# A change to a kernel

A Trainium2 kernel in raw Bass. Each change is traced through the code before it is run; then its result is given, and at the end why.

## The inputs

From the reference program:

~~~python
kernel_name = 'mk_vit_tower_d2_tok_img256_r4_cf2a62'
~~~

The reference program's inputs, by name, type and shape:

~~~text
x: float32 [4, 64, 64, 64]
L0_tok_qkv_w: float32 [192, 64]
L0_tok_qkv_b: float32 [192]
L0_tok_proj_w: float32 [64, 64]
L0_tok_proj_b: float32 [64]
L0_attn_W_qkv: float32 [192, 64]
L0_attn_W_proj: float32 [64, 64]
L0_attn_b_proj: float32 [64]
L0_attn_temperature: float32 [1]
L0_ffn_route_id: int32 [64]
L0_ffn_Wi: float32 [128, 64]
L0_ffn_bi: float32 [128]
L0_ffn_Wr: float32 [2, 16, 128, 128]
L0_ffn_br: float32 [2, 16, 128]
L0_ffn_Ws: float32 [2, 1, 128, 128]
L0_ffn_bs: float32 [2, 1, 128]
L0_ffn_Wo: float32 [64, 128]
L0_ffn_bo: float32 [64]
L1_attn_Wqkv: float32 [64, 192]
L1_attn_bqkv: float32 [192]
L1_ffn_weight: float32 [1, 8, 64, 64]
L1_ffn_proj_w: float32 [8, 64]
L1_ffn_proj_b: float32 [8]
L1_ffn_scale: float32 [1, 1, 64]
~~~

## The kernel

This version passes the check below. Parts that the changes do not touch are left out, as marked.

~~~python
from contextlib import ExitStack
import numpy as np
import concourse.bass as bass
from concourse import mybir
F32 = mybir.dt.float32
BF16 = mybir.dt.bfloat16
I32 = mybir.dt.int32
ALU = mybir.AluOpType
ACT = mybir.ActivationFunctionType
AX = mybir.AxisListType
P = 128
B, H, W, C = 4, 64, 64, 64
NH, HD = 8, 8
TOK = B * H * W
TILES = TOK // P
WIN = 8
QP = 4
NQ = QP * QP
HALF = 3
KS = QP + 2 * HALF
NKL = KS * KS
NKT = WIN * WIN
NC = W // QP
GUARD = 16
EDGES = GUARD + HALF * W
FLAT = B * H * W + 2 * EDGES
LEAD = 5
EDGE = (C - 1, 0)
HOT = (0, 1)
BIG = 1.0e9
TINY = 2.0 ** -126
HID, NEXP, NLAY = 128, 16, 2
NG = 8
EPS = 1e-5
ALPHA = 0.99
STRIPS = H // QP
def head_rows():
    r = np.arange(P)
    return r // 32, r % 32 // HD, r % HD
def key_order():
    order = []
    for first, n in ((3, QP), (7, 3), (0, 3)):
        order += [r * KS + first + k for r in range(KS) for k in range(n)]
    return order
def shape_tables():
# ... lines 46 to 50 left out
    _, use, d = head_rows()
# ... lines 52 to 80 left out
    t["edge"] = np.tile(edge.reshape(STRIPS, 2, 8, NKL)[:, :, :, order].reshape(STRIPS, 2, 8 * NKL), (B, 1, 1))
# ... lines 82 to 91 left out
    t["decay_q"] = np.tile((ALPHA ** (i + 1) / np.sqrt(C))[None, :], (P, 2)).astype(np.float32)
# ... lines 93 to 104 left out
def build(nc, a, out):
    ctx = ExitStack()
    with ctx:
        def sb(name, shape, dt=F32):
            return ctx.enter_context(nc.sbuf_tensor(name, shape, dt))
        def sem(name):
            return ctx.enter_context(nc.semaphore(name))
        bank = {n: ctx.enter_context(nc.psum_tensor("ps_" + n, [P, 512], F32)) for n in ("T", "J1", "AV", "OT")}
        double = [ctx.enter_context(nc.psum_tensor("ps_D%d" % n, [P, 1024], F32)) for n in range(2)]
# ... lines 114 to 169 left out
        PARTS = 96
# ... lines 171 to 173 left out
        k_d = nc.dram_tensor("k_d", (C, FLAT), F32, kind="Internal").ap()
        v_d = nc.dram_tensor("v_d", (FLAT, C), F32, kind="Internal").ap()
        q_d = nc.dram_tensor("q_d", (NSTRIP, P, P), F32, kind="Internal").ap()
# ... lines 177 to 190 left out
        def named(prefix, *names):
            return {n: sem(prefix + "_" + n) for n in names}
        def times(count, most=None):
            if isinstance(count, int):
                return max(min(count, most) if most else count, 0) + 1
            return count + 1
        s_settled = sem("settled")
        def settle(eng):
            eng.sem_inc(s_settled, 1)
        T1 = named("tok", "x_in", "xT_ps", "xT_sb", "qk_ps", "rope_mul", "rope", "k_ps", "k_sb", "v_ps", "v_sb", "max_ps", "max_done", "top_ps", "top_sb",
                   "scores", "exp_done", "av_done", "rec_done", "attn_out", "proj", "h_done")
        T2 = named("loc", "q_in", "k_in", "edge_in0", "edge_in1", "v_in0", "v_in1", "q_block", "k_patch", "max_ps", "max_done", "maxT", "negmax",
                   "scores", "exp_done", "av_done", "rec_done", "attn_out", "proj", "h_done")
        L = named("pre", "stats", "mv", "veps", "rstd", "xn", "xT_ps", "xT_sb", "kq_ps", "v_ps", "k_sb", "q_sb", "v_sb", "stored0", "stored1",
                  "padded", "biased")
        FF = named("ffn", "stats", "mv", "veps", "rstd", "xn", "xT_ps", "xT_sb", "w_in", "hid_ps", "hid_sb", "biased", "out_ps", "h_done")
        RT = named("ret", "stats", "mv", "veps", "rstd", "xn", "xT_ps", "xT_sb", "uv_ps", "ud", "v", "kd", "s_ps", "sd", "state", "out_ps", "h_done")
        BN = named("bin", "stats", "mv", "veps", "rstd", "xn", "xs", "g_ps", "gates", "x_ps", "xg", "x_in", "w_ps", "sign", "clip",
                   "y_part", "ysum", "y_ps", "ys", "y", "stored")
        CREDIT = 4
        def credited(count):
            return count + 1 + CREDIT
# ... lines 213 to 215 left out
        def top_half(ap):
            return ap.bitcast(BF16).rearrange("p (n e) -> p n e", e=2)[:, :, 1]
        s_loc, m_loc = [bank["S0"], bank["S1"]], [bank["J2"], bank["MX"]]
        def rows_of(x):
            return slice(C * x, C * (x + 1))
        def window(ab, p):
            w = 4 * ab + p
            return slice(w * NKT, (w + 1) * NKT)
        def inside(i):
            return i if not isinstance(i, int) or 0 <= i < NSTRIP else None
        def staggered(eng, strips):
            for j in range(8):
                strips(j, j % 2)
            with eng.Fori(8, NSTRIP - 2, 2) as j:
                strips(j, 0)
                strips(j + 1, 1)
            for j in range(NSTRIP - 2, NSTRIP + 7):
                strips(j, j % 2)
        def ring(n, par):
            return double[(n + par) % 2]
        def unit(k, par):
            return ring(k - 1 if k < 6 else k, par)
        def strips_ahead(eng, front, strip):
            front()
            strip(0, 0)
            strip(0, 1)
            full = (NSTRIP - LEAD - 1) // 2
            with eng.Fori(1, full) as j:
                strip(j, 0)
                strip(j, 1)
            for j in range(full, NSTRIP // 2):
                strip(j, 0)
                strip(j, 1)
        def ahead(j, par):
            i = j * 2 + par
            m = i + LEAD
            return m if not isinstance(i, int) or m < NSTRIP else None
        def made(j, par):
            i = j * 2 + par
            return min(i + LEAD + 1, NSTRIP) if isinstance(i, int) else i + LEAD + 1
        def pairs(eng, part, end=1):
            part(0, 0)
            part(0, 1)
            with eng.Fori(1, NT // 2 - end) as j:
                part(j, 0)
                part(j, 1)
            for j in range(NT // 2 - end, NT // 2):
                part(j, 0)
                part(j, 1)
        def after(j, par):
            return (j, 1) if par == 0 else (j + 1, 0)
        def before(j, par):
            return (j, 0) if par == 1 else (j - 1, 1)
        NT = TOK // 512
        NS = TOK // 256
        def value_rows(i, group):
            first, n = ((0, QP), (1, 3), (NC - 1, 3))[group]
            src = v_d[bass.ds(i * (QP * W) + GUARD + first, NC), :]
            return bass.AP(src.tensor, src.offset, [[W * C, KS], [NC * C, n], [1, NC * C]])
        def value_keys(par, group):
            at, n = ((0, QP), (QP * KS, 3), (7 * KS, 3))[group]
            return v_patch[at:at + KS * n, par, :, :].rearrange("k a c -> k (a c)")
        block = ctx.enter_context(nc.Block())
        @block.sync
        def _(sp):
# ... lines 281 to 293 left out
            def x_in(i):
                sp.wait_ge(T1["xT_ps"], times(i))
                sp.dma_start(xin[:, :, :], x_v[:, bass.ds(i * 4, 4), :]).then_inc(T1["x_in"], 16)
# ... lines 297 to 323 left out
            def stored(pair, par):
                sp.wait_ge(L["stored%d" % par], times((pair + 1) * 48))
            def keys_in(i):
                sp.wait_ge(T2["k_patch"], times(i * 2))
                settle(sp)
                for x in range(2):
                    sp.dma_start(key_st[rows_of(x), :], k_d[:, bass.ds(i * (QP * W) + GUARD - 8 + 8 * x, KS * W + 8)]).then_inc(T2["k_in"], 16)
                sp.wait_ge(T2["q_block"], times(i))
                settle(sp)
                sp.dma_start(q_st[:, :], q_d[bass.ds(i, 1), :, :].rearrange("a r n -> (a r) n")).then_inc(T2["q_in"], 16)
            def edge_in(i, par):
                sp.wait_ge(T2["scores"], credited((i - 1) * 2))
                settle(sp)
                sp.dma_start(key_rows[EDGE[0]:C + EDGE[1] + 1, par, :], a["edge"][bass.ds(i, 1), :, :].rearrange("a x n -> (a x) n")).then_inc(T2["edge_in%d" % par], 16)
            def front():
                store_rows(0, 0)
                store_rows(1, 1)
                sp.wait_ge(L["padded"], times(16 * 4))
                stored(0, 0)
                stored(0, 1)
                keys_in(0)
                store_rows(2, 0)
            def strip(j, par):
                i = j * 2 + par
                flat = isinstance(i, int)
                edge_in(i, par)
                if not flat or i + 2 < NS:
                    stored(j + 1, par)
                if not flat or i + 1 < NS:
                    keys_in(i + 1)
                if not flat or i + 3 < NS:
                    store_rows(i + 3, 1 - par)
# ... lines 356 to 358 left out
            def weights_in(i):
                sp.wait_ge(FF["hid_sb"], times(i * 3))
                settle(sp)
                e = sp.value_load(route_x[0:1, bass.ds(i, 1)], min_val=0, max_val=NEXP)
                sp.dma_start(w_exp[:, :, :], experts[:, :, bass.ds(e, 1), :].rearrange("p l a n -> p l (a n)")).then_inc(FF["w_in"], 16)
            def store(i):
                sp.wait_ge(BN["y"], times(i + 1))
                settle(sp)
                sp.dma_start(o_v[:, bass.ds(i * 2, 2), :], yo[:, :, :]).then_inc(BN["stored"], 16)
            def spread_in(g, par):
                sp.wait_ge(BN["xg"], times(g + 1))
                sp.wait_ge(BN["w_ps"], times((g - 1) * 8))
                for part in range(3):
                    for n in range(4):
                        sp.dma_start(x_parts[par][32 * part:32 * (part + 1), 1024 * n:1024 * (n + 1)], xg[32 * n:32 * (n + 1), :]).then_inc(BN["x_in"], 16)
            def strips(j, par):
                if not isinstance(j, int) or j < NS:
                    weights_in(j)
                p, g = inside(j - 7), inside(j - 4)
                if p is not None:
                    store(p)
                if g is not None:
                    spread_in(g, par)
# ... lines 382 to 386 left out
        def _(gp):
# ... lines 388 to 411 left out
            def patches(buf):
                v = buf[:, :]
                near = bass.AP(v.tensor, v.offset + 8, [list(v.ap[0]), [1, 8], [NC, QP * KS]])
                far = bass.AP(v.tensor, v.offset + 9, [list(v.ap[0]), [1, 8], [NC - 2, 2], [W, KS], [NC, 3]])
                return near, far
            def inv_std(name, q, i):
                _, _, veps, rstd = ln_sb[name]
                gp.wait_ge(q["veps"], times(i + 1))
                gp.tensor_tensor(rstd[:, :], veps[:, :], minus_half[:, 0:veps.shape[1]], ALU.pow).then_inc(q["rstd"], 1)
            def norm_and_bias(m):
                inv_std("pre", L, m)
                bias_rows(m)
            def bias_rows(m):
                gp.wait_ge(L["xn"], times((m + 1) * 2))
                settle(gp)
                gp.tensor_tensor(h[:, bass.ds(m * 2, 2), :], h[:, bass.ds(m * 2, 2), :],
                                 bias2[:, :].rearrange("p (a c) -> p a c", a=1).broadcast_to((P, 2, C)), ALU.add).then_inc(L["biased"], 1)
            def strip_patches(i, par):
                gp.wait_ge(T2["q_in"], times((i + 1) * 16))
                gp.wait_ge(T2["scores"], credited((i - 1) * 2))
                settle(gp)
                gp.tensor_tensor(q_block[:, par, :].rearrange("c (p h q) -> c p h q", h=NH, q=NQ),
# ... lines 434 to 442 left out
            def front():
                for m in range(LEAD + 1):
                    norm_and_bias(m)
                gp.wait_ge(T1["scores"], times(NT * 2))
                strip_patches(0, 0)
                strip_patches(1, 1)
            def strip(j, par):
                i = j * 2 + par
                m = made(j, par)
                nxt = not isinstance(i, int) or i + 2 < NS
                if not isinstance(m, int) or m < NS:
                    inv_std("pre", L, m)
                if nxt:
                    strip_patches(i + 2, par)
                if not isinstance(m, int) or m < NS:
                    bias_rows(m)
# ... lines 459 to 478 left out
        def _(pe):
            def turn(src, width, n, q, k):
                settle(pe)
                for t in range(n):
                    mm = pe.transpose(bank["T"][0:width, t * P:(t + 1) * P], src(t), ident[:, :])
                mm.then_inc(q[k], 1)
            pe.sem_inc(T2["scores"], CREDIT)
            pe.sem_inc(T2["av_done"], CREDIT)
            for stage in (FF, RT, BN):
# ... lines 488 to 493 left out
            def tok_turn(i):
                pe.wait_ge(T1["x_in"], times((i + 1) * 16))
                pe.wait_ge(T1["rope_mul"], times((i - 1) * 2 + 1))
                pe.wait_ge(T1["v_sb"], times(i * 4))
                turn(lambda t: xin[:, t, :], C, 4, T1, "xT_ps")
            def tok_qk(i):
                pe.wait_ge(T1["xT_sb"], times(i + 1))
                pe.wait_ge(T1["rope_mul"], times(i * 2))
                pe.wait_ge(T1["k_sb"], times(i * 2))
                settle(pe)
                pe.matmul(bank["T"][:, :], w_qk[:, :], xT[:, :], start=True, stop=True)
                pe.matmul(bank["J1"][:, :], w_qk_swap[:, :], xT[:, :], start=True, stop=True).then_inc(T1["qk_ps"], 1)
            def tok_keys(i, par):
                pe.wait_ge(T1["rope"], times(i + 1))
                settle(pe)
                pe.matmul(bank["J1"][:, :], key_shift[:, :], rot[:, par, :], start=True, stop=True).then_inc(T1["k_ps"], 1)
            def tok_v(i):
                pe.wait_ge(T1["rope_mul"], times(i * 2 + 1))
                settle(pe)
                for p in range(4):
                    for ab in range(2):
                        mm = pe.matmul(bank["T"][C * ab:C * (ab + 1), p * C:(p + 1) * C], xT[0:C, window(ab, p)], w_v1[0:C, :], start=True, stop=True)
                mm.then_inc(T1["v_ps"], 1)
# ... lines 517 to 530 left out
            def tok_top(i):
                pe.wait_ge(T1["max_done"], times((i + 1) * 4))
                settle(pe)
                pe.transpose(s_tok[3][:, 0:P], top1[:, :, :].rearrange("q j n -> q (j n)"), ident[:, :]).then_inc(T1["top_ps"], 1)
            def tok_scores(i, par):
                pe.wait_ge(T1["top_sb"], times(i + 1))
                settle(pe)
                for g in range(2):
                    for p in range(4):
                        for e in range(2):
# ... lines 541 to 546 left out
                            for j in (2 * g, 2 * g + 1):
                                r = slice(32 * j, 32 * (j + 1))
                                for ab in range(2):
                                    m = slice(C * ab, C * (ab + 1))
                                    mm = pe.matmul(s_tok[j][m, at], k_tok[par][r, e, window(ab, p)], rot[r, par, window(ab, p)], start=False, stop=True)
                    mm.then_inc(T1["scores"], 1)
            def tok_values(i, par):
                pe.wait_ge(T1["exp_done"], times(i * 4 + 4))
# ... lines 555 to 568 left out
            def tok_project(i):
                pe.wait_ge(T1["attn_out"], times(i + 1))
                pe.wait_ge(T1["h_done"], times(i))
                settle(pe)
                for y in range(4):
                    for y2 in range(2):
                        for ab in range(2):
                            at = 32 * (2 * y2 + ab)
                            mm = pe.matmul(bank["OT"][at:at + 32, y * C:(y + 1) * C], aT1[:, 32 * (2 * y + y2):32 * (2 * y + y2 + 1)],
                                           w_p1_rows[:, ab, :], start=True, stop=True)
                mm.then_inc(T1["proj"], 1)
# ... lines 580 to 607 left out
            def pre_turn(m):
                pe.wait_ge(L["xn"], times((m + 1) * 2))
                pe.wait_ge(L["xT_sb"], times(m))
                settle(pe)
                for t in range(2):
                    mm = pe.transpose(bank["T"][0:C, 256 + t * P:256 + (t + 1) * P], xn[:, t, :], ident[:, :])
                mm.then_inc(L["xT_ps"], 1)
            def pre_values(m, par):
                pe.wait_ge(L["xT_sb"], times(m + 1))
                pe.wait_ge(L["v_sb"], times(m))
                settle(pe)
                for t in range(2):
                    mm = pe.matmul(bank["OT"][:, 256 + t * C:256 + (t + 1) * C], xnp[:, par, :].rearrange("c (n t) -> c t n", t=2)[:, t, :], w_v2[:, :], start=True, stop=True)
                mm.then_inc(L["v_ps"], 1)
            def pre_keys(m, par, added):
                pe.wait_ge(L["k_sb"], times(m))
                pe.wait_ge(L["q_sb"], times(m))
                pe.wait_ge(T2["h_done"], times(added))
                settle(pe)
                pe.matmul(bank["J1"][:, 256:512], w_kq2[:, :], xnp[:, par, :], start=True, stop=True).then_inc(L["kq_ps"], 1)
            def peak(j, par, g):
                i = j * 2 + par
                if g == 0:
                    pe.wait_ge(T2["q_block"], times(i + 1))
                    pe.wait_ge(T2["k_patch"], times((i + 1) * 2))
                    pe.wait_ge(T2["edge_in%d" % par], times((j + 1) * 16))
                pe.wait_ge(T2["max_done"], times(i * 4 + 2 * g))
                settle(pe)
                n = 4 * NKL
                for x in range(2):
                    pe.matmul(m_loc[x][:, 0:n], top_half(q_rows[rows_of(x), :]), top_half(key_rows[rows_of(x), par, g * n:(g + 1) * n]), start=True, stop=False)
                for u in range(4):
                    for x in range(2):
                        at = 4 * g + u
                        mm = pe.matmul(m_loc[x][:, u * NKL:(u + 1) * NKL], top_half(q_block[rows_of(x), par, at * P:(at + 1) * P]),
                                       top_half(key_patch[rows_of(x), par, at * NKL:(at + 1) * NKL]), start=False, stop=u == 3)
                mm.then_inc(T2["max_ps"], 1)
            def turn_maxima(i, turned):
                pe.wait_ge(L["xT_sb"], times(turned))
                pe.wait_ge(T2["max_done"], times((i + 1) * 4))
                pe.wait_ge(T2["negmax"], times(i))
                pe.transpose(bank["T"][:, 0:P], m_sb[:, :], ident[:, :]).then_inc(T2["maxT"], 1)
            def scores(j, par, g):
                i = j * 2 + par
                if g == 0:
                    pe.wait_ge(T2["negmax"], times(i + 1))
                pe.wait_ge(T2["exp_done"], times(i * 4 + 2 * g))
                settle(pe)
                for u in range(4):
                    for x in range(2):
                        at = 4 * g + u
                        pe.matmul(s_loc[x][0:NKL, u * P:(u + 1) * P], top_half(key_rows[rows_of(x), par, at * NKL:(at + 1) * NKL]), mT[rows_of(x), par, :],
                                  start=True, stop=False)
                    for x in range(2):
                        at = 4 * g + u
                        mm = pe.matmul(s_loc[x][0:NKL, u * P:(u + 1) * P], key_patch[rows_of(x), par, at * NKL:(at + 1) * NKL],
                                       q_block[rows_of(x), par, at * P:(at + 1) * P], start=False, stop=True)
                mm.then_inc(T2["scores"], 1)
            def values(j, par, g):
                i = j * 2 + par
                if g == 0:
                    pe.wait_ge(T2["v_in%d" % par], times((j + 1) * 48))
                    pe.wait_ge(T2["attn_out"], times(i))
                    pe.wait_ge(L["v_sb"], times(made(j, par)))
                pe.wait_ge(T2["exp_done"], times(i * 4 + 2 * g + 2))
                settle(pe)
                sums = bank["OT"][:, 0:P].rearrange("m (r p c) -> m p r c", r=QP, c=QP)
                attn = bank["AV"][:, :].rearrange("m (a r p c) -> m p a r c", a=4, r=QP, c=QP)
                for hd in range(4):
                    for x in range(2):
                        for e in range(2):
                            m = slice(32 * (2 * x + e), 32 * (2 * x + e + 1))
                            at = prob1[0:NKL, 2 * g + x, :].rearrange("k (p h r c) -> k h p r c", p=4, h=NH, r=QP)[:, 4 * e + hd, :, :, :]
                            pe.matmul(sums[m, 4 * g:4 * g + 4, :, :], ones_h[0:NKL, hd, :], at, start=hd == 0, stop=hd == 3)
                for u in range(4):
                    for x in range(2):
                        for e in range(2):
                            m = slice(32 * (2 * x + e), 32 * (2 * x + e + 1))
                            at = prob1[0:NKL, 2 * g + x, u * P + C * e:u * P + C * (e + 1)].rearrange("k (a r c) -> k a r c", a=4, r=QP)
                            mm = pe.matmul(attn[m, 4 * g + u, :, :, :], v_patch[:, par, 8 * x + 4 * g + u, 32 * e:32 * (e + 1)], at, start=True, stop=True)
                mm.then_inc(T2["av_done"], 1)
            def project(i, taken):
                pe.wait_ge(L["k_sb"], times(taken))
                pe.wait_ge(L["q_sb"], times(taken))
                pe.wait_ge(T2["attn_out"], times(i + 1))
                pe.wait_ge(T2["h_done"], times(i))
                settle(pe)
                for t in range(2):
                    for a4 in range(4):
                        for r in (2 * t, 2 * t + 1):
                            for x in range(2):
                                at = C * (r % 2) + 32 * x
                                mm = pe.matmul(bank["J1"][at:at + 32, t * C:(t + 1) * C], aT1[rows_of(x), a4 * P + 32 * r:a4 * P + 32 * (r + 1)],
                                               w_p2[rows_of(x), a4, :], start=a4 == 0, stop=a4 == 3)
                mm.then_inc(T2["proj"], 1)
            def front():
                for m in range(LEAD):
                    pre_turn(m)
                    pre_values(m, m % 2)
                    pre_keys(m, m % 2, 0)
                peak(0, 0, 0)
                peak(0, 0, 1)
                turn_maxima(0, LEAD)
            def strip(j, par):
                i = j * 2 + par
                m = ahead(j, par)
                first, last = isinstance(i, int) and i == 0, isinstance(i, int) and i == NS - 1
                scores(j, par, 0)
                if not last:
                    peak(*after(j, par), 0)
                if m is not None:
                    pre_turn(m)
                if not first:
                    project(i - 1, min(i + LEAD, NS) if isinstance(i, int) else i + LEAD)
                if m is not None:
                    pre_values(m, 1 - par)
                scores(j, par, 1)
                if not last:
                    peak(*after(j, par), 1)
                values(j, par, 0)
                if m is not None:
                    pre_keys(m, 1 - par, i)
                if not last:
                    turn_maxima(i + 1, made(j, par))
                values(j, par, 1)
            strips_ahead(pe, front, strip)
            project(NS - 1, NS)
            pe.matmul(bank["AV"][:, C:C + P], w_qT[:, :], w_kT[:, :], start=True, stop=True).then_inc(s_qk, 1)
            def strips(j, par):
                f, r, g, n, q, p = (inside(j - k) for k in (1, 2, 4, 5, 6, 7))
                turns = min(max(j, 0), NSTRIP + 3) if isinstance(j, int) else j
                def weights(k, half, d):
                    settle(pe)
                    for oh in range(2):
                        for a in range(2):
                            at = (2 * (k % 2) + a) * 4 + k // 2
                            mm = pe.matmul(d[:, a * 512 + oh * 256:a * 512 + (oh + 1) * 256], w_parts[:, at, oh, :, :].rearrange("r i o -> r (i o)"),
                                           x_parts[half][:, at * 256:(at + 1) * 256], start=True, stop=True)
                    mm.then_inc(BN["w_ps"], 1)
                def signed(q, k):
                    if k == 1:
                        pe.wait_ge(BN["clip"], times(q + 1))
                    else:
                        pe.wait_ge(BN["sign"], times(q * 7 + (k if k else 1)))
                def reduce(q, pair):
                    if pair == 0:
                        signed(q, 0)
                    signed(q, 2 * pair + 1)
                    settle(pe)
                    for k in (2 * pair, 2 * pair + 1):
                        for cg in range(4):
                            mm = pe.matmul(bank["AV"][32 * cg:32 * (cg + 1), 0:256], lane_sum[:, int(k == 1), :], sgn[:, k % 4, cg * 256:(cg + 1) * 256],
                                           start=k == 0, stop=k == 7)
                    mm.then_inc(BN["y_part"], 1)
                if q is not None:
                    if isinstance(q, int) and q == 0:
                        pe.wait_ge(BN["xg"], times(2))
                    else:
                        signed(q - 1, 7)
                    weights(1, par, unit(1, par))
                if p is not None:
                    reduce(p, 3)
                if f is not None or g is not None:
                    if f is not None:
                        pe.wait_ge(FF["xn"], times((f + 1) * 2))
                    if g is not None:
                        pe.wait_ge(BN["xn"], times((g + 1) * 2))
                        pe.wait_ge(BN["gates"], times(g))
                    if p is not None:
                        pe.wait_ge(BN["ys"], times(p))
                    pe.wait_ge(FF["xT_sb"], times(j - 1))
                    settle(pe)
                    for t in range(2):
                        mm = pe.transpose(bank["T"][:, t * P:(t + 1) * P], xn_fg[:, t, :], ident[:, :])
                    mm.then_inc(FF["xT_ps"], 1)
                if q is not None:
                    signed(q, 0)
                    weights(2, par, unit(2, par))
                if q is not None:
                    signed(q, 1)
                    weights(3, par, unit(3, par))
                if f is not None or g is not None:
                    pe.wait_ge(FF["xT_sb"], times(turns))
                    if f is not None:
                        pe.wait_ge(FF["h_done"], times(f))
                    if g is not None:
                        pe.wait_ge(BN["xs"], times(g + 1))
                    settle(pe)
                    if f is not None:
                        pe.matmul(bank["J1"][:, 0:256], w_i[0:C, :], xfgT[0:C, :], start=True, stop=True).then_inc(FF["hid_ps"], 1)
                    if g is not None:
                        pe.matmul(bank["T"][:, 0:256], w_gate[C:P, :], xfgT[C:P, :], start=True, stop=True).then_inc(BN["g_ps"], 1)
                if q is not None:
                    pe.wait_ge(BN["ysum"], times(q))
                    reduce(q, 0)
                if r is not None:
                    pe.wait_ge(RT["xn"], times((r + 1) * 2))
                    pe.wait_ge(RT["h_done"], times(r))
                    settle(pe)
                    for t in range(2):
                        mm = pe.transpose(bank["OT"][:, t * P:(t + 1) * P], xn_r[:, t, :], ident[:, :])
                    mm.then_inc(RT["xT_ps"], 1)
# ... lines 810 to 897 left out
        def _(act):
# ... lines 899 to 901 left out
            def tok_turned(i):
                act.wait_ge(T1["xT_ps"], times(i + 1))
                act.activation(xT[0:C, :].rearrange("c (n r w) -> c n r w", n=8, r=WIN),
                               bank["T"][0:C, :].rearrange("c (r n w) -> c n r w", n=8, r=WIN), ACT.Copy).then_inc(T1["xT_sb"], 1)
            def tok_keys(i, par):
                act.wait_ge(T1["k_ps"], times(i + 1))
                for e in range(2):
                    act.activation(k_tok[par][:, e, :], bank["J1"][:, :], ACT.Copy, scale=head_row[:, e:e + 1]).then_inc(T1["k_sb"], 1)
            def tok_v(i, par):
                act.wait_ge(T1["v_ps"], times(i + 1))
                act.wait_ge(T1["av_done"], times(i - 1))
                for ab in range(2):
                    for e in range(2):
                        m = slice(C * ab, C * (ab + 1))
                        at = HD * (2 * e + ab)
                        act.activation(v_tok[par][m, :, 4 * e:4 * e + 4, at:at + HD],
                                       bank["T"][m, 0:256].rearrange("k (p h d) -> k p h d", p=4, d=HD)[:, :, 4 * e:4 * e + 4, :], ACT.Copy).then_inc(T1["v_sb"], 1)
            def tok(j, par):
                i = j * 2 + par
                last = isinstance(i, int)
                act.wait_ge(T1["top_ps"], times(i + 1))
                act.activation(top1_T[:, :], s_tok[3][:, 0:P], ACT.Copy, scale=-1.0).then_inc(T1["top_sb"], 1)
                act.wait_ge(T1["av_done"], times(i))
                for n in range(4):
                    act.wait_ge(T1["scores"], times(i * 2 + n // 2 + 1))
                    act.activation(prob1[:, n, :], s_tok[n][:, :], ACT.Exp).then_inc(T1["exp_done"], 1)
                if not last or i + 1 < NT:
                    tok_keys(i + 1, 1 - par)
                    tok_v(i + 1, 1 - par)
                if not last or i + 2 < NT:
                    tok_turned(i + 2)
            tok_turned(0)
            tok_keys(0, 0)
            tok_v(0, 0)
            tok_turned(1)
            pairs(act, tok)
            act.wait_ge(s_later, 16 * NLATER)
            act.wait_ge(s_const, NCONST)
            def pre_turned(m, par):
                act.wait_ge(L["xT_ps"], times(m + 1))
                act.wait_ge(L["kq_ps"], times(m - 1))
                act.activation(xnp[0:C, par, :].rearrange("c (r b q) -> c r b q", r=QP, b=QP),
                               bank["T"][0:C, 256:512].rearrange("c (r q b) -> c r b q", r=QP, b=QP), ACT.Copy).then_inc(L["xT_sb"], 1)
            def pre_values(m, pair, par):
                act.wait_ge(L["v_ps"], times(m + 1))
                act.wait_ge(L["stored%d" % par], times(pair * 48))
                act.activation(v_sb[:, par, :, :], bank["OT"][:, 256:384].rearrange("p (t c) -> p t c", t=2), ACT.Copy).then_inc(L["v_sb"], 1)
            def pre_keys(m, pair, par):
                act.wait_ge(L["kq_ps"], times(m + 1))
                act.wait_ge(L["stored%d" % par], times(pair * 48))
                act.activation(kpad[:, par, :], bank["J1"][0:C, 256:512], ACT.Copy).then_inc(L["k_sb"], 1)
            def neg_max(i, par):
                act.wait_ge(T2["maxT"], times(i + 1))
                act.activation(mT[:, par, :], bank["T"][:, 0:P], ACT.Copy, scale=-1.0).then_inc(T2["negmax"], 1)
            def front():
                for m in range(LEAD):
                    pre_turned(m, m % 2)
                    pre_values(m, m // 2, m % 2)
                    pre_keys(m, m // 2, m % 2)
                neg_max(0, 0)
                act.wait_ge(T1["av_done"], times(NT))
                act.wait_ge(L["padded"], times(16 * 4))
                for par in range(2):
                    act.wait_ge(L["stored%d" % par], times(48))
                for group in range(3):
                    values_in(0, 0, group)
            def values_in(i, par, group):
                act.wait_ge(T2["av_done"], credited((i - 1) * 2))
                settle(act)
                act.dma_start(value_keys(par, group), value_rows(i, group)).then_inc(T2["v_in%d" % par], 16)
            def strip(j, par):
                i = j * 2 + par
                m = ahead(j, par)
                more = not isinstance(i, int) or i + 1 < NS
                def weights(g):
                    act.wait_ge(T2["scores"], credited(i * 2 + g + 1))
                    act.wait_ge(T2["av_done"], credited((i - 1) * 2 + g + 1))
                    for x in range(2):
                        act.activation(prob1[0:NKL, 2 * g + x, :], s_loc[x][0:NKL, :], ACT.Exp).then_inc(T2["exp_done"], 1)
                weights(0)
                if m is not None:
                    pre_turned(m, 1 - par)
                if not isinstance(i, int) or i + 2 < NS:
                    act.wait_ge(L["stored%d" % par], times((j + 2) * 48))
                if more:
                    values_in(i + 1, 1 - par, 0)
                if m is not None:
                    pre_values(m, j + 2 + par, 1 - par)
                if more:
                    values_in(i + 1, 1 - par, 1)
                weights(1)
                if m is not None:
                    pre_keys(m, j + 2 + par, 1 - par)
                if more:
                    neg_max(i + 1, 1 - par)
                    values_in(i + 1, 1 - par, 2)
            strips_ahead(act, front, strip)
            def strips(j, par):
                f, r, g, q, p = (inside(j - k) for k in (1, 2, 4, 6, 7))
                def sign(k):
                    act.wait_ge(BN["w_ps"], times(q * 8 + k + 1))
                    act.wait_ge(BN["y_part"], times(q * 4 + k // 2 - 1))
                    act.activation(sgn[:, k % 4, :], unit(k, par)[:, :], ACT.Sign).then_inc(BN["sign"], 1)
                if q is not None:
                    sign(0)
                if p is not None:
                    act.wait_ge(BN["y_part"], times(p * 4 + 4))
                    act.wait_ge(BN["y_ps"], times(p))
                    act.activation(ysum[:, :], bank["AV"][:, 0:256], ACT.Copy).then_inc(BN["ysum"], 1)
                if f is not None or g is not None:
                    act.wait_ge(FF["xT_ps"], times(j))
                    act.activation(xfgT[:, :], bank["T"][:, 0:256], ACT.Copy).then_inc(FF["xT_sb"], 1)
                if g is not None:
                    act.wait_ge(BN["x_ps"], times(g))
                    act.activation(xs[:, :], bank["T"][:, 0:256], ACT.Sign).then_inc(BN["xs"], 1)
                if q is not None:
                    sign(2)
                if f is not None:
                    act.wait_ge(FF["hid_ps"], times(f * 3 + 1))
                    act.activation(hidT[:, 0, :], bank["J1"][:, 0:256], ACT.Relu, bias=b_i[:, 0:1]).then_inc(FF["hid_sb"], 1)
                if r is not None:
                    act.wait_ge(RT["xT_ps"], times(r + 1))
                    act.activation(xrT[:, :], bank["OT"][:, 0:256], ACT.Copy).then_inc(RT["xT_sb"], 1)
                if q is not None:
                    sign(3)
                if f is not None:
                    act.wait_ge(FF["hid_ps"], times(f * 3 + 2))
                    act.activation(hidT[:, 1, :], bank["J1"][:, 0:256], ACT.Relu, bias=w_exp[:, 0, HID:HID + 1]).then_inc(FF["hid_sb"], 1)
                if q is not None:
                    sign(4)
                if r is not None:
                    act.wait_ge(RT["ud"], times(r + 1))
                    act.activation(v3[:, :, :], bank["OT"][:, 256:384].rearrange("p (t c) -> p t c", t=2), ACT.Copy).then_inc(RT["v"], 1)
                if q is not None:
                    sign(5)
                if f is not None:
                    act.wait_ge(FF["hid_ps"], times(f * 3 + 3))
                    act.activation(hidT[:, 2, :], bank["J1"][:, 0:256], ACT.Relu, bias=w_exp[:, 1, HID:HID + 1]).then_inc(FF["hid_sb"], 1)
                if q is not None:
                    for k in range(6, 8):
                        sign(k)
            staggered(act, strips)
        @block.vector
        def _(dve):
            def moments(name, q, i, src):
                stats, mv, veps, _ = ln_sb[name]
                n = stats.shape[1]
                for t in range(n):
                    dve.bn_stats(stats[:, t, :], src(t)).then_inc(q["stats"], 1)
                for t in range(n):
                    dve.wait_ge(q["stats"], times(i * n + t + 1))
                    settle(dve)
                    dve.bn_aggr(mv[:, t, :], stats[:, t, :]).then_inc(q["mv"], 1)
                dve.wait_ge(q["mv"], times((i + 1) * n))
                dve.tensor_scalar(veps[:, :], mv[:, :, 1], EPS, None, ALU.add).then_inc(q["veps"], 1)
            def normalize(name, q, i, src, dst, turned, count):
                _, mv, _, rstd = ln_sb[name]
                dve.wait_ge(q["rstd"], times(i + 1))
                dve.wait_ge(turned, times(count))
                for t in range(mv.shape[1]):
                    s = src(t)
                    d = dst(t)
                    if len(d.shape) == 3:
                        s = s.rearrange("p (a c) -> p a c", a=1).broadcast_to((P, 2, C))
                    dve.tensor_scalar(d, s, mv[:, t, 0:1], rstd[:, t:t + 1], ALU.subtract, ALU.mult).then_inc(q["xn"], 1)
            def rows(t0, n):
                return h[:, bass.ds(t0, n), :]
            def row(t0):
                return lambda t: h[:, bass.ds(t0 + t, 1), :].rearrange("p a c -> p (a c)")
            dve.wait_ge(s_w, 16 * NFIRST)
            dve.wait_ge(s_const, NFIRST_CONST)
            dve.wait_ge(s_bias, 1)
            dve.tensor_copy(bias1[:, :], bank["AV"][:, 0:C]).then_inc(s_bias, 1)
            dve.wait_ge(s_bias, 2)
            def routes():
                dve.wait_ge(s_later, 16 * NLATER)
                dve.wait_ge(s_const, NCONST)
                dve.tensor_copy(route_f[:, :], route_i[:, :]).then_inc(s_parts, 1)
                dve.tensor_scalar(route_ok[:, :], route_i[:, :], 0.0, None, ALU.is_ge).then_inc(s_route, 1)
                dve.wait_ge(s_route, 1)
                dve.scalar_tensor_tensor(out=route_ok[:, :], in0=route_i[:, :], scalar=float(NEXP), in1=route_ok[:, :], op0=ALU.is_lt, op1=ALU.mult).then_inc(s_route, 1)
                dve.wait_ge(s_route, 2)
                dve.scalar_tensor_tensor(out=route_f[:, :], in0=route_i[:, :], scalar=-float(NEXP), in1=route_ok[:, :], op0=ALU.add, op1=ALU.mult).then_inc(s_parts, 1)
                dve.wait_ge(s_parts, 2)
                dve.tensor_scalar(route_x[:, :], route_f[:, :], float(NEXP), None, ALU.add).then_inc(s_route, 1)
            def tok_rope(i, par):
                dve.wait_ge(T1["qk_ps"], times(i + 1))
                dve.wait_ge(T1["rope"], times(i))
                dve.tensor_tensor(t_cos[:, :], bank["T"][:, :], cos[:, :], ALU.mult).then_inc(T1["rope_mul"], 1)
                dve.tensor_tensor(t_sin[:, :], bank["J1"][:, :], sin[:, :], ALU.mult).then_inc(T1["rope_mul"], 1)
                dve.wait_ge(T1["rope_mul"], times((i + 1) * 2))
                dve.wait_ge(T1["scores"], times((i - 1) * 2))
                dve.tensor_tensor(rot[:, par, :], t_cos[:, :], t_sin[:, :], ALU.add).then_inc(T1["rope"], 1)
            def tok_rows(i):
                dve.wait_ge(T1["proj"], times(i + 1))
                settle(dve)
                dve.tensor_tensor(rows(i * 4, 4), bank["OT"][:, 0:256].rearrange("p (t c) -> p t c", t=4),
                                  bias1[:, :].rearrange("p (a c) -> p a c", a=1).broadcast_to((P, 4, C)), ALU.add).then_inc(T1["h_done"], 1)
            def tok_normalize(i):
                dve.wait_ge(T1["av_done"], times(i + 1))
                dve.reciprocal(rec1[:, :], bank["AV"][:, 256:512]).then_inc(T1["rec_done"], 1)
                dve.wait_ge(T1["rec_done"], times(i + 1))
                dve.wait_ge(T1["proj"], times(i))
                dve.tensor_tensor(aT1[:, 0:256].rearrange("r (y p x) -> r p y x", y=WIN, p=4),
                                  bank["AV"][:, 0:256].rearrange("r (p y x) -> r p y x", p=4, y=WIN),
                                  rec1[:, :].rearrange("r (p y x) -> r p y x", p=4, y=WIN), ALU.mult).then_inc(T1["attn_out"], 1)
            def tok_max(i):
                dve.wait_ge(T1["top_ps"], times(i))
                for j in range(4):
                    dve.wait_ge(T1["max_ps"], times(i * 2 + j // 2 + 1))
                    dve.tensor_reduce(top1[:, j, 0:NH], s_tok[j][:, :].rearrange("q (w k) -> q w k", k=NKT), AX.X, ALU.max).then_inc(T1["max_done"], 1)
            def tok(j, par):
                i = j * 2 + par
                last = isinstance(i, int)
                if not last or i + 1 < NT:
                    tok_max(i + 1)
                if not last or i:
                    tok_rows(i - 1)
                if not last or i + 2 < NT:
                    tok_rope(i + 2, par)
                tok_normalize(i)
            tok_rope(0, 0)
            tok_max(0)
            tok_rope(1, 1)
            pairs(dve, tok)
            tok_rows(NT - 1)
            routes()
            def pre_norm(m):
                normalize("pre", L, m, row(m * 2), lambda t: xn[:, t, :], L["xT_ps"], m)
            def pre_moments(m):
                moments("pre", L, m, row(m * 2))
            def pre_queries(m, pair, par):
                dve.wait_ge(L["kq_ps"], times(m + 1))
                dve.wait_ge(L["stored%d" % par], times(pair * 48))
                dve.tensor_scalar(q_sb[C:P, par, :].rearrange("c (p r w) -> c p r w", p=16, r=QP),
                                  bank["J1"][C:P, 256:512].rearrange("c (r w p) -> c p r w", p=16, r=QP),
                                  temp[C:P, :], float(HD ** -0.5), ALU.mult, ALU.mult).then_inc(L["q_sb"], 1)
            def maxima(i, g):
                dve.wait_ge(T2["max_ps"], times(i * 2 + g + 1))
                dve.wait_ge(T2["maxT"], times(i))
                for x in range(2):
                    dve.tensor_reduce(m_sb[:, C * x + HOT[x] + 4 * g:C * x + HOT[x] + 4 * g + 4], m_loc[x][:, 0:4 * NKL].rearrange("p (u n) -> p u n", u=4),
                                      AX.X, ALU.max).then_inc(T2["max_done"], 1)
            def weigh(i):
                dve.wait_ge(T2["av_done"], credited((i + 1) * 2))
                dve.reciprocal(rec2[:, :], bank["OT"][:, 0:P]).then_inc(T2["rec_done"], 1)
                dve.wait_ge(T2["rec_done"], times(i + 1))
                dve.wait_ge(T2["proj"], times(i))
                dve.tensor_tensor(aT1[:, :].rearrange("m (a n) -> m a n", a=4), bank["AV"][:, :].rearrange("m (a n) -> m a n", a=4),
                                  rec2[:, :].rearrange("m (a n) -> m a n", a=1).broadcast_to((P, 4, P)), ALU.mult).then_inc(T2["attn_out"], 1)
            def residual(i):
                dve.wait_ge(L["biased"], times(i + 1))
                dve.wait_ge(T2["proj"], times(i + 1))
                dve.tensor_tensor(rows(i * 2, 2), bank["J1"][:, 0:128].rearrange("p (t c) -> p t c", t=2), rows(i * 2, 2), ALU.add).then_inc(T2["h_done"], 1)
            def front():
                pre_moments(0)
                pre_norm(0)
                pre_moments(1)
                for m in range(LEAD):
                    pre_norm(m + 1)
                    if m + 2 <= LEAD:
                        pre_moments(m + 2)
                    pre_queries(m, m // 2, m % 2)
                maxima(0, 0)
                maxima(0, 1)
            def strip(j, par):
                i = j * 2 + par
                m = ahead(j, par)
                nxt = made(j, par)
                more = not isinstance(nxt, int) or nxt < NS
                first, last = isinstance(i, int) and i == 0, isinstance(i, int) and i == NS - 1
                if not last:
                    maxima(i + 1, 0)
                if not first:
                    residual(i - 1)
                if more:
                    pre_moments(nxt)
                if not last:
                    maxima(i + 1, 1)
                if more:
                    pre_norm(nxt)
                if m is not None:
                    pre_queries(m, j + 2 + par, 1 - par)
                weigh(i)
            strips_ahead(dve, front, strip)
            residual(NS - 1)
            dve.wait_ge(T2["h_done"], times(NS))
            def add_rows(i, ps, q):
                dve.tensor_tensor(rows(i * 2, 2), bank[ps][:, 0:128].rearrange("p (t c) -> p t c", t=2), rows(i * 2, 2), ALU.add).then_inc(q["h_done"], 1)
            def gate_weights(j):
                if j == 0:
                    dve.tensor_copy(spread[:, :], spread_f[:, :]).then_inc(s_placed, 1)
                    dve.tensor_copy(lane_sum[:, 0, :], lane_sum_f[:, :]).then_inc(s_placed, 1)
                    dve.tensor_scalar(lane_sum[:, 1, :], lane_sum_f[:, :], 1.0 / TINY, None, ALU.mult).then_inc(s_placed, 1)
                    dve.tensor_copy(half_sum[:, :], half_sum_f[:, :]).then_inc(s_qk, 1)
                    dve.wait_ge(s_qk, 2)
                    dve.tensor_copy(w_qk3[:, :], bank["AV"][:, C:C + P]).then_inc(s_qk, 1)
                    dve.wait_ge(s_gate_w, 16)
                    dve.tensor_copy(w_high, w_bin).then_inc(s_placed, 1)
                    dve.wait_ge(s_placed, 4)
                    dve.tensor_tensor(w_rest, w_bin, w_high, ALU.subtract).then_inc(s_placed, 1)
                if j == 1:
                    dve.wait_ge(s_placed, 5)
                    dve.tensor_copy(w_mid, w_rest).then_inc(s_placed, 1)
                    dve.tensor_copy(w_sel[0:32, :], w_high[0:32, :]).then_inc(s_placed, 1)
                if j == 2:
                    dve.wait_ge(s_placed, 7)
                    dve.tensor_tensor(w_sel[64:96, :], w_rest[64:96, :], w_mid[64:96, :], ALU.subtract).then_inc(s_placed, 1)
                    dve.tensor_copy(w_sel[32:64, :], w_mid[32:64, :]).then_inc(s_placed, 1)
                if j == 3:
                    dve.wait_ge(s_placed, 9)
                if j in (3, 4):
                    for lane in (2 * j - 6, 2 * j - 5):
                        dve.tensor_scalar(w_parts[0:PARTS, :, :, lane, :], w_sel.rearrange("p (n h o) -> p n h o", n=16, h=2),
                                          lane_mask[0:PARTS, lane:lane + 1], None, ALU.mult).then_inc(s_placed, 1)
            def strips(j, par):
                e, f, r, b, g, q, p = (inside(j - k) for k in (0, 1, 2, 3, 4, 6, 7))
                turns = min(max(j, 0), NSTRIP + 3) if isinstance(j, int) else j
                if q is not None:
                    dve.wait_ge(BN["w_ps"], times(q * 8 + 2))
                    dve.wait_ge(BN["y_part"], times(q * 4 - 1))
                    dve.tensor_scalar(sgn[:, 1, :], unit(1, par)[:, :], -TINY, TINY, ALU.max, ALU.min).then_inc(BN["clip"], 1)
                if r is not None:
                    normalize("ret", RT, r, row(r * 2), lambda t: xn_r[:, t, 0:C], RT["xT_ps"], r)
                    dve.wait_ge(RT["s_ps"], times(r))
                    dve.wait_ge(RT["xn"], times((r + 1) * 2))
                    dve.tensor_scalar(kd3[:, 0, 0:C + 1], xn_r[:, 0, 0:C + 1], decay_k[:, :], None, ALU.mult).then_inc(RT["kd"], 1)
                    dve.tensor_scalar(kd3[:, 1, 0:C + 1], xn_r[:, 1, 0:C + 1], decay_k[:, :], keep[:, 0, bass.ds(r, 1)], ALU.mult, ALU.mult).then_inc(RT["kd"], 1)
                if b is not None:
                    dve.wait_ge(RT["out_ps"], times(b + 1))
                    dve.tensor_tensor(rows(b * 2, 2), bank["OT"][:, 256:384].rearrange("p (t c) -> p t c", t=2), rows(b * 2, 2), ALU.add).then_inc(RT["h_done"], 1)
                if g is not None:
                    dve.wait_ge(BN["g_ps"], times(g + 1))
                    dve.wait_ge(BN["xg"], times(g))
                    dve.tensor_scalar(gates[:, :], bank["T"][:, 0:256], b_gate[:, 0:1], 0.0, ALU.add, ALU.is_gt).then_inc(BN["gates"], 1)
                if b is not None:
                    dve.wait_ge(RT["h_done"], times(b + 1))
                    settle(dve)
                    moments("bin", BN, b, row(b * 2))
                if e is not None:
                    moments("ffn", FF, e, row(e * 2))
                if r is not None:
                    dve.wait_ge(RT["uv_ps"], times(r + 1))
                    dve.tensor_tensor(ud3[:, :], bank["OT"][:, 0:256], decay_q[:, :], ALU.mult).then_inc(RT["ud"], 1)
                if p is not None:
                    dve.wait_ge(BN["y_ps"], times(p + 1))
                    dve.wait_ge(BN["y"], times(p))
                    dve.tensor_tensor(ys[:, :, :], bank["T"][:, 256:256 + 2 * C].rearrange("p (t c) -> p t c", t=2),
                                      scale_bc[:, :].rearrange("p (a c) -> p a c", a=1).broadcast_to((P, 2, C)), ALU.mult).then_inc(BN["ys"], 1)
                if e is not None:
                    normalize("ffn", FF, e, row(e * 2), lambda t: xn_fg[:, t, 0:C], FF["xT_ps"], turns)
                if b is not None:
                    normalize("bin", BN, b, row(b * 2), lambda t: xn_fg[:, t, C:P], FF["xT_ps"], turns)
                if g is not None:
                    dve.wait_ge(BN["x_ps"], times(g + 1))
                    dve.wait_ge(BN["gates"], times(g + 1))
                    dve.wait_ge(BN["x_in"], times(g * 192))
                    dve.tensor_tensor(xg[:, :].rearrange("r (n t) -> r n t", n=4), ring(5, par)[:, :].rearrange("r (n t) -> r n t", n=4),
                                      gates[:, :].rearrange("r (a t) -> r a t", a=1).broadcast_to((P, 4, 256)), ALU.mult).then_inc(BN["xg"], 1)
                if p is not None:
                    dve.wait_ge(BN["ys"], times(p + 1))
                    dve.wait_ge(BN["stored"], times(p * 16))
                    dve.tensor_tensor(yo[:, :, :], ys[:, :, :], rows(p * 2, 2), ALU.add).then_inc(BN["y"], 1)
                if r is not None:
                    dve.wait_ge(RT["s_ps"], times(r + 1))
                    dve.wait_ge(RT["state"], times(r * 2))
                    dve.scalar_tensor_tensor(out=state[:, 2 * par + 1, :], in0=state[:, 2 * par, :], scalar=float(ALPHA ** P),
                                             in1=bank["OT"][:, 384:384 + C], op0=ALU.mult, op1=ALU.add).then_inc(RT["state"], 1)
# ... lines 1270 to 1286 left out
NFIRST, NLATER, NFIRST_CONST = 12, 32, 9
NSTRIP = TOK // 256
NCONST = 20
def _with_bias(w, b):
    return np.concatenate([w, b[None, :]], 0)
def kernel(x, L0_tok_qkv_w, L0_tok_qkv_b, L0_tok_proj_w, L0_tok_proj_b, L0_attn_W_qkv, L0_attn_W_proj, L0_attn_b_proj,
# ... lines 1293 to 1300 left out
    j, use, d = head_rows()
# ... lines 1302 to 1314 left out
    arr["w_p2"] = np.tile(np.where(part, n(L0_attn_W_proj).T[:, None, :], np.float32(0.0)), (2, 1, 1))
# ... lines 1316 to 1326 left out
    arr["w_gate"] = np.pad(np.tile(n(L1_ffn_proj_w).T, (1, P // NG)), ((C, 0), (0, 0)))
    arr["b_gate"] = np.tile(n(L1_ffn_proj_b), P // NG).reshape(P, 1)
    arr["w_bin"] = np.tile(n(L1_ffn_weight)[0].reshape(NG, 4, 4, 4, C).transpose(3, 0, 2, 1, 4).reshape(32, -1), (3, 1))
# ... lines 1330 to 1334 left out
    for k, v in arr.items():
        v = np.ascontiguousarray(v)
        arrays["in_" + k] = v
        aps[k] = nc.dram_tensor("in_" + k, v.shape, mybir.dt.from_np(v.dtype), kind="ExternalInput").ap()
    o = nc.dram_tensor("out_0", (B, H * W, C), F32, kind="ExternalOutput").ap()
# ... lines 1340 to 1342 left out
~~~

## The check

Each version is built for the chip and then run in the instruction-level simulator with its race detector on. The run must end, and the outputs must be finite and agree with the reference within bounds. A version can fail by a data race, a semaphore race, a deadlock, NaN or inf, wrong values, a read of memory that it has not written, or a refusal by the build. The simulator fills memory that was never written with NaN and refuses most reads of bytes that still belong to an earlier tile.

## Change 1, to the kernel above

~~~diff
--- before.py
+++ after.py
@@ -717,11 +717,11 @@
                     peak(*after(j, par), 0)
                 if m is not None:
                     pre_turn(m)
+                scores(j, par, 1)
                 if not first:
                     project(i - 1, min(i + LEAD, NS) if isinstance(i, int) else i + LEAD)
                 if m is not None:
                     pre_values(m, 1 - par)
-                scores(j, par, 1)
                 if not last:
                     peak(*after(j, par), 1)
                 values(j, par, 0)
@@ -985,12 +985,10 @@
                     act.wait_ge(L["stored%d" % par], times((j + 2) * 48))
                 if more:
                     values_in(i + 1, 1 - par, 0)
-                if m is not None:
-                    pre_values(m, j + 2 + par, 1 - par)
-                if more:
                     values_in(i + 1, 1 - par, 1)
                 weights(1)
                 if m is not None:
+                    pre_values(m, j + 2 + par, 1 - par)
                     pre_keys(m, j + 2 + par, 1 - par)
                 if more:
                     neg_max(i + 1, 1 - par)
@@ -1172,16 +1170,16 @@
                 first, last = isinstance(i, int) and i == 0, isinstance(i, int) and i == NS - 1
                 if not last:
                     maxima(i + 1, 0)
+                if more:
+                    pre_moments(nxt)
                 if not first:
                     residual(i - 1)
-                if more:
-                    pre_moments(nxt)
                 if not last:
                     maxima(i + 1, 1)
+                if m is not None:
+                    pre_queries(m, j + 2 + par, 1 - par)
                 if more:
                     pre_norm(nxt)
-                if m is not None:
-                    pre_queries(m, j + 2 + par, 1 - par)
                 weigh(i)
             strips_ahead(dve, front, strip)
             residual(NS - 1)
~~~

### Trace

1. The diff, hunk by hunk.
- PE `strip`: `scores(j, par, 1)` (banks S0/S1) moves ahead of `project(i-1)` (J1) and `pre_values(m)` (OT).
- ACT `strip`: `values_in(i+1, 1-par, 1)` (a DMA to `v_patch`) follows group 0 directly. `pre_values` (OT to `v_sb`) moves behind `weights(1)`.
- DVE `strip`: `pre_moments(nxt)` (`stats`, `mv`, `veps`) moves ahead of `residual(i-1)` (J1, `h`). `pre_queries(m)` (J1 to `q_sb`) moves ahead of `pre_norm(nxt)` (`xn`).
- No count, shape or operand changes.

2. Does the earlier `scores(j,par,1)` overwrite S0/S1 under the exponentials? It waits `exp_done` at `times(i*4+2)`. At i=0 that is both reads of `weights(0)`, at i=10 it is 42 increments, and at i=63 it is 254. ACT runs `weights(0)` first in its strip, and that needs only `scores(j,par,0)` and older `values`. The wait orders the banks and can be met. S0/S1 differ from the J2/MX used by `peak`.

3. Did any reader rely on `scores` coming after `project`? The users of `T2["scores"]` are `weights`, `edge_in` and `strip_patches`. `edge_in(i+1)` waits `credited(i*2)`, so strips 0..i-1 have finished with that parity of `key_rows`. `strip_patches(i+2)` waits `credited((i+1)*2)`, so strip i is finished with `q_block`, and `peak(i)` was issued earlier still. Neither needs J1 or OT. The strip_patches tail is left out, but its printed wait is unchanged.

4. Can `pre_values(m)` on PE write OT while DVE reads it in `weigh(i-1)`? `project(i-1)` still precedes it and waits `attn_out` at `times(i)`, issued after the OT reciprocal, which `rec_done` confirms. At i=0 there is no earlier `weigh`. The ACT read of m-1 is covered by `pe.wait_ge(L["v_sb"], times(m))`.

5. ACT now reads OT later. Can PE `values(j,par,0)` write OT[:,0:128] in the meantime? That would be a bank conflict. `pe.wait_ge(L["v_sb"], times(made(j, par)))` asks for m+1 copies: 6 at i=0, m=5, and 16 at i=10. It holds PE until ACT `pre_values(m)` is complete. DVE `weigh(i)` waits for both `av_done` of strip i, which lie after that.

6. Does this hold close a cycle? PE at `values(j,0)` needs ACT `pre_values(m)`, which follows `weights(1)`, which needs `scores(j,1)` (already issued) and `values(i-1,1)` (previous strip). It also needs `v_ps` of m, issued before `peak(next,1)`, and `stored[1-par]` at `pair*48`. For i=0, pair=2: rows 1 and 3 stored. SP issues row i+3 in its strip i after `keys_in(i+1)`, which needs patches of strip i only. store_rows is left out, and strip 3's data was made in the front. No cycle there; with the old PE order, `scores(j,1)` had no dependency on ACT `pre_values` either.

7. Does issuing `values_in` groups 0 and 1 together harm anything? Both wait `av_done` at `credited(i*2)`, so `values` through strip i-1 are done with `v_patch[1-par]`. PE waits the full `times((j+1)*48)`, three DMAs of 16; the Trainium skill's DMA page says only the full count means landed. The `stored` wait for strip i+2 still precedes both DMAs.

8. DVE `pre_moments(nxt)`: at i=0, nxt=6. The old `veps` was read by GpSimd before `rstd`, on which `pre_norm(5)` waited. `mv` was read by `pre_norm(5)`, and the `rec_done` wait in `weigh` lies between (for i=0 it is the wait on `stats` in `moments`, behind the later `bn_stats` and ahead of `bn_aggr`). `h` rows of tile 6 are changed only by `bias_rows(6)`, which waits `xn` of 6, while `residual(i-1)` touches other rows. GpSimd gets `veps` sooner.

9. DVE `pre_queries(m)` now blocks `pre_norm(nxt)`. Does PE need `pre_norm(nxt)` before `pre_keys(m)`? `pre_keys` waits `k_sb` and `q_sb` at `times(m)` and `h_done` at `times(i)`; `residual(i-1)` precedes on DVE. `values(j,0)` needs `attn_out` at `times(i)`, from the last strip. `peak(next,1)` needs `maxima(i+1,0)`. `turn_maxima` needs `maxima(i+1,1)`, also ahead of `pre_queries`. `xn` of nxt is used by `pre_turn` only in strip i+1, and by GpSimd `bias_rows` last in its strip. No cycle.

10. J1: `project(i-1)` waits `k_sb` and `q_sb` at m, and `pre_keys(m)` waits `h_done`. Of the output of `pre_keys(m)` ACT reads partitions 0..63 and DVE 64..127, which are different quadrants. T: `turn_maxima` waits `xT_sb` at m+1, and `pre_turn` follows the `negmax` wait of `scores(j,0)`. Both are kept.

11. Tail: for i=59..63 `m` is None and `made` clamps to 64. `values` then waits for 64 copies, all made by strip 58. At i=63 `more` on ACT is false, so neither DMA group is issued, as before. DVE drops `pre_moments` and `pre_norm` from i=58, where nxt=64, while `pre_queries(63)` still runs.

12. No fault was found. The riskiest access is the later ACT read of OT beside the `values` sums, closed by the `L["v_sb"]` wait at `times(made(j, par))`. The forecast is a pass.

Verdict before the run: it passes the check (chance of passing: 92 in 100).

### Result

The version passed the check. It also gave the right result on a Trainium2 chip.

## Why change 1 passed

A near version failed with a data race:

~~~text
PsumBankConflict: PSUM bank conflict (core 0): PE WRITE(ps_OT) and the earlier DVE READ(ps_OT) both use PSUM bank 3, partitions 0-31, and nothing orders them: the earlier instruction is DVE instruction #390 and engine PE is only synchronized with DVE instructions through #389.
Prior Instruction I-8515 : DVE Reciprocal wait:S[loc_av_done]>=7 out=[dt.float32@rec2_set:[[128, 128], [1, 128]]] in=[dt.float32@ps_OT_set:[[512, 128], [1, 128]]]  update:S[loc_rec_done]++1
[cut]
~~~

From that version to this one:

~~~diff
--- before.py
+++ after.py
@@ -719,8 +719,8 @@
                     pre_turn(m)
                 scores(j, par, 1)
+                if not first:
+                    project(i - 1, min(i + LEAD, NS) if isinstance(i, int) else i + LEAD)
                 if m is not None:
                     pre_values(m, 1 - par)
-                if not first:
-                    project(i - 1, min(i + LEAD, NS) if isinstance(i, int) else i + LEAD)
                 if not last:
                     peak(*after(j, par), 1)
~~~

The change could most easily have broken at bank OT. PE `pre_values(m, 1 - par)` writes columns 256 and up, while DVE `weigh(i - 1)` reads columns 0 to 127 of the same bank. The Trainium skill's PSUM page gives the rule: two engines must not access one bank and quadrant at once, even at disjoint columns.

`project(i - 1, ...)` still precedes `pre_values`. Its `pe.wait_ge(T2["attn_out"], times(i + 1))`, called with i - 1, needs i increments. The increment for strip i - 1 follows `dve.wait_ge(T2["rec_done"], times(i + 1))`, so the reciprocal has finished. `pre_values` itself waits for `xT_sb` and `v_sb`. Behind `xT_sb` stands DVE's `xn` of tile m, which comes before that reciprocal in the DVE queue, so neither wait covers the reciprocal.

The near version issued `pre_values` before `project`. Its message names a PE write of `ps_OT` against the DVE Reciprocal waiting for `loc_av_done` at 7, which is `credited((i + 1) * 2)` at i = 0. The writer is not named, but is likely `pre_values(6)` in strip 1, ahead of `project(0)`. Restoring the order of those two calls is the only difference, and the version passed.

The other bank risk, ACT's later OT copy against the sums in `values`, is held by `pe.wait_ge(L["v_sb"], times(made(j, par)))`.

The trace in hindsight. The forecast was right. Step 4 decided it, with `project` ahead of `pre_values` and the `attn_out` wait. Step 12 ranked ACT's OT copy as riskiest, while the near version broke at the place step 4 had closed.

Step 6 is false in "`scores(j,1)` had no dependency on ACT `pre_values` either". In the old order PE `pre_values(m)` stood before it and waits `L["v_sb"]` at `times(m)`, so it depended on ACT's copy of m - 1. The no-cycle finding is unaffected. Step 8 is too narrow in saying that the `h` rows of tile 6 "are changed only by `bias_rows(6)`": `residual(6)` also writes them, but in strip 7, behind its wait on `L["biased"]`, which `bias_rows(6)` raises only after the `xn` of 6, so its finding stands.

Step 6 also rested partly on the left-out `store_rows`, and step 3 on the left-out tail of `strip_patches`. The pass settles both doubts for the simulator, and the chip run gave the right result.

To carry over. When matmul calls are reordered on PE, check for each PSUM bank whether a call's position behind a neighbour's wait was its only ordering against another engine's read of that bank, even at other columns.
